# A change to a kernel

A Trainium2 kernel in raw Bass. Each change is traced through the code before it is run; then its result is given, and at the end why.

## The inputs

From the reference program:

~~~python
kernel_name = 'mk_perceiver_d1_seqx_r2_c8b27d'
~~~

The reference program's inputs, by name, type and shape:

~~~text
x: float32 [1, 512, 512]
ctx_1024: float32 [1, 8192, 512]
fside_BxSxS2_0: float32 [1, 512, 8192]
L0_xattn_Wq: float32 [512, 512]
L0_xattn_bq: float32 [512]
L0_xattn_Wk: float32 [512, 512]
L0_xattn_bk: float32 [512]
L0_xattn_Wv: float32 [512, 512]
L0_xattn_bv: float32 [512]
L0_xattn_beta_risk: float32 []
L0_xattn_beta_prio: float32 []
L0_xattn_beta_impl: float32 []
L0_attn_W_qkv: float32 [1536, 512]
L0_attn_b_qkv: float32 [1536]
L0_ffn_gate_w: float32 [8, 512]
L0_ffn_experts_gate_up: float32 [8, 1408, 512]
L0_ffn_experts_down: float32 [8, 512, 704]
L0_ffn_shared_gate_w: float32 [1408, 512]
L0_ffn_shared_up_w: float32 [1408, 512]
L0_ffn_shared_down_w: float32 [512, 1408]
L0_ffn_shared_expert_gate_w: float32 [1, 512]
~~~

## The kernel

This version passes the check below. Parts that the changes do not touch are left out, as marked.

~~~python
from contextlib import ExitStack
import concourse.bass as bass
from concourse import mybir
F32 = mybir.dt.float32
F32R = mybir.dt.float32r
ALU = mybir.AluOpType
ACT = mybir.ActivationFunctionType
AX_X = mybir.AxisListType.X
P = 128
D = 512
S = 512
T = 8192
KC = D // P
ST = S // P
CT = T // P
U = 4
E = 8
NI = 704
SH = 11
CH = 3
WIDE = (256, 256, 192)
HALF = NI - 5 * P
# ... lines 23 to 29 stand in the diff
HL = 3
# ... lines 31 to 38 left out
DOWN = tuple(reversed(range(ST)))
# ... lines 40 to 46 stand in the diff
        base = 16512
        def at(name, shape, dt, kb):
            return nc.alloc_sbuf_tensor_at(name, shape, dt, offset=base + int(kb * KB))
        def sem(name):
            return scope.enter_context(nc.semaphore(name))
        x = at("x", [P, ST, D], F32, 0)
        ident = at("ident", [P, P], F32, 8)
# ... lines 54 to 61 left out
        rstd = at("rstd", [P, ST], F32, 10.34375)
# ... lines 63 to 66 left out
        rinv = at("rinv", [P, ST], F32, 10.5)
# ... lines 68 to 80 stand in the diff
        diag_b = at("diag_b", [P, ST, P], F32, 28)
# ... lines 82 to 112 left out
        ln = at("ln", [P, ST, D], F32, 174)
# ... lines 114 to 136 left out
        raw_d = [at(f"raw_d{c}", [P, 2, D], F32, kb) for c, kb in enumerate((130, 134, 138))]
        wu_hi = [at(f"wu_hi{c}", [P, KC, 2 * WIDE[c]], F32R, kb) for c, kb in enumerate((142, 72, 90))]
# ... lines 139 to 151 stand in the diff
        l_hi = at("l_hi", [P, KC, S], F32R, 182)
        l_lo = at("l_lo", [P, KC, S], F32R, 190)
        gated_e = at("gated_e", [P, CH, 2 * P], F32, 56)
        hid_e = at("hid_e", [P, CH, 2 * P], F32, 60)
        hh_e = at("hh_e", [P, CH, 2 * P], F32R, 48)
        hl_e = at("hl_e", [P, CH, 2 * P], F32R, 52)
        cmp_gt = at("cmp_gt", [P, ST, E * E], F32, 64)
# ... lines 159 to 169 stand in the diff
        extra_from = at("extra_from", [P, E], F32, 151.3125)
        rank_of = at("rank_of", [P, CH, E], F32, 151.34375)
# ... lines 172 to 181 stand in the diff
        lgT = at("lgT", [P, S], F32, 202)
        before = at("before", [P, P], mybir.dt.bfloat16, 204)
# ... lines 184 to 190 stand in the diff
        wv_loaded, wqkv_loaded, bqkv_loaded, out_stored = sem("wv_loaded"), sem("wqkv_loaded"), sem("bqkv_loaded"), sem("out_stored")
# ... lines 192 to 216 left out
        sc_psum, nbias_ready, probs_ready, pT_psum, pT_ready, y_psum = sem("sc_psum"), sem("nbias_ready"), sem("probs_ready"), sem("pT_psum"), sem("pT_ready"), sem("y_psum")
# ... lines 218 to 229 stand in the diff
        down_hi_ready, down_lo_ready = sem("down_hi_ready"), sem("down_lo_ready")
        whi_ready, wlo_ready, g_psum, u_psum = sem("whi_ready"), sem("wlo_ready"), sem("g_psum"), sem("u_psum")
        silu_done, prod_done, hhi_ready, h_ready, down_done = sem("silu_done"), sem("prod_done"), sem("hhi_ready"), sem("h_ready"), sem("down_done")
        block = scope.enter_context(nc.Block())
        @block.sync
        def _(sp):
            for st in range(0, ST, 2):
                sp.dma_start(x[:, st, :], x_in[st * P:(st + 1) * P, :]).then_inc(x_loaded[st], 16)
            for k in range(0, KC, 2):
                sp.dma_start(wq[:, k, :], wq_in[:, k, :]).then_inc(wq_loaded[k], 16)
# ... lines 240 to 251 left out
            for s in range(R2):
                sp.dma_start(ring2[:, s, :, :], ctx_in[s]).then_inc(ring2_full[s], 16)
            refill1(CT // U // 2, CT // U)
            def refill2(first, last):
                with sp.Fori(first, last) as g:
                    for s in range(R2):
                        sp.wait_ge(lo2_ready, g * R2 + (s - R2 + 1))
                        sp.dma_start(ring2[:, s, :, :], ctx_in[g * R2 + s]).then_inc(ring2_full[s], 16)
            refill2(1, 4)
            sp.wait_ge(exp_done, 6)
# ... lines 262 to 290 stand in the diff
            extra = sp.value_load(more[0:1, 0:1], min_val=0, max_val=MORE)
            for m in range(MORE):
                with sp.If(extra > m):
                    load_unit(E + m, sp.value_load(which[0:1, m:m + 1], min_val=0, max_val=E - 1))
            for st in range(ST):
                sp.wait_ge(added, st + 1)
                sp.dma_start(out[st * P:(st + 1) * P, :], x[:, st, :]).then_inc(out_stored, 16)
            sp.wait_ge(out_stored, 16 * ST)
        @block.gpsimd
        def _(pool):
            steps = [0]
            def step(ins):
                steps[0] += 1
                ins.then_inc(pool_step, 1)
                pool.wait_ge(pool_step, steps[0])
# ... lines 306 to 310 left out
            step(pool.affine_select(out=causal[:, :], in_=causal[:, :], compare_op=ALU.is_ge, fill=NEG,
                                    base=0, pattern=[[-1, P]], channel_multiplier=1))
            step(pool.memset(lower[:, :], 1.0))
# ... lines 314 to 319 stand in the diff
                                   ALU.subtract).then_inc(wqlo_ready, 1)
            for k in range(0, KC, 2):
                pool.wait_ge(wkhi_ready, k // 2 + 1)
                pool.tensor_tensor(wk_lo[:, k:k + 2, :], wk[:, k:k + 2, :], wk_hi[:, k:k + 2, :].bitcast(F32),
                                   ALU.subtract).then_inc(wklo_ready, 1)
            with pool.Fori(0, CT // U) as g:
                for s in range(U):
                    pool.wait_ge(hi1_ready, g * U + (s + 1))
                    pool.tensor_tensor(c_lo[:, s % 2, :], ring1[:, s, 0, :], c_hi[:, s % 2, :].bitcast(F32),
                                       ALU.subtract).then_inc(lo1_ready, 1)
            def low_parts(n, slot, w_slot_):
                pool.wait_ge(whi_ready, n + 1)
                pool.tensor_tensor(w_lo[w_slot_][:, 0:2, :], raw[:, slot, 0:2, :], w_hi[w_slot_][:, 0:2, :].bitcast(F32),
                                   ALU.subtract).then_inc(wlo_ready, 1)
                pool.wait_ge(down_hi_ready, n + 1)
                pool.tensor_tensor(w_lo[w_slot_][:, 2, :], raw[:, slot, 2, :], w_hi[w_slot_][:, 2, :].bitcast(F32),
                                   ALU.subtract).then_inc(down_lo_ready, 1)
            low_parts(0, 0, 0)
            pool.wait_ge(y_psum, ST)
            pool.iota(slot_row[:, :], pattern=[[1, P]], base=0, channel_multiplier=0,
                      allow_small_or_imprecise_dtypes=True).then_inc(iota_ready, 1)
            pool.iota(token_row[:, :], pattern=[[1, S]], base=1, channel_multiplier=0,
# ... lines 342 to 349 stand in the diff
                act.dma_start(x[:, st, :], x_in[st * P:(st + 1) * P, :]).then_inc(x_loaded[st], 16)
# ... lines 351 to 353 left out
            act.dma_start(betas[:, :], betas_in.to_broadcast([P, 3])).then_inc(small_loaded, 16)
# ... lines 355 to 452 left out
            with act.Fori(LATE_FROM // R2, CT // 2 // R2) as g:
                for s in range(R2):
                    pair(g, s)
                    c = g * R2 + (s - LATE_FROM)
                    act.activation(late_h[:, c, :], late[:, c, :], ACT.Copy).then_inc(late_hi, 1)
            act.wait_ge(pv_done, CT // 2 + 2)
            act.dma_start(bqkv_b[:, :], bqkv_in.to_broadcast([P, D])).then_inc(bqkv_loaded, 16)
            for k in range(0, KC, 2):
# ... lines 461 to 467 stand in the diff
# ... lines 468 to 471 left out
            for st in range(ST):
                act.wait_ge(v_ready, st + 1)
                act.activation(v_hi[:, st, :], v32[:, st % 2, :], ACT.Copy).then_inc(v_hi_ready, 1)
            for j in range(2 * KC):
                act.wait_ge(qkv_psum, ST + j + 1)
                to = (aq_hi if j < KC else ak_hi)[:, j % KC, :]
                act.activation(to, ps[:, (4 + j) % 8, :], ACT.Identity, bias=cols[:, 8 + j:9 + j]).then_inc(qk2_ready, 1)
# ... lines 479 to 487 left out
            def shared_high(n):
                slot, w = n % RAW, n % HL
                act.wait_ge(down_done, n + (1 - HL + CREDIT))
                act.wait_ge(raw_full[slot], 16 * (n // RAW + 1))
                act.activation(w_hi[w][:, 0:2, :], raw[:, slot, 0:2, :], ACT.Copy).then_inc(whi_ready, 1)
                act.activation(w_hi[w][:, 2, :], raw[:, slot, 2, :], ACT.Copy).then_inc(down_hi_ready, 1)
            def silu(n):
                act.wait_ge(g_psum, n + 1)
                act.wait_ge(prod_done, n + (1 - 2 + CREDIT))
                act.activation(gated[:, n % 2, :], ps[:, n % 2, :], ACT.Silu).then_inc(silu_done, 1)
            def up_high(u, c):
# ... lines 499 to 522 stand in the diff
                               ACT.Copy).then_inc(xg_hi_ready, 1)
            def unit(u, first=False, last=False):
# ... lines 525 to 532 left out
                if not last:
                    up_high(u + 1, 1)
# ... lines 535 to 543 stand in the diff
                    down_high(u + 1, 0)
                    act.wait_ge(y_psum_e, u * CH + 2)
# ... lines 546 to 566 left out
            act.activation(lgT[0:E + 1, :], ps[0:E + 1, 4, :], ACT.Copy).then_inc(lgT_ready, 1)
# ... lines 568 to 574 stand in the diff
                    act.wait_ge(wb_psum, 1)
                    act.activation(wb[:, :], ps[:, 7, :], ACT.Copy).then_inc(wb_ready, 1)
                if n + 2 < SH:
# ... lines 578 to 580 left out
                if n == SH - 3:
                    act.wait_ge(down_lo_ready, 8)
                    up_high(0, 1)
# ... lines 584 to 590 stand in the diff
            act.wait_ge(down_done, 9 + CREDIT)
            down_high(0, 1)
            unit(0, first=True)
            act.wait_ge(more_ready, 1)
            final = act.value_load(more[0:1, 0:1], min_val=0, max_val=MORE) + (E - 1)
# ... lines 596 to 599 left out
        def _(pe):
# ... lines 601 to 603 left out
            def turn_ln(n, i, st, src, bank):
                pe.wait_ge(ln_ready, (n - 1) * ST + i + 1)
                for k in range(KC):
                    mm = pe.transpose(ps[:, bank + st, k * P:(k + 1) * P], src[:, st, k * P:(k + 1) * P],
                                      ident[:, :])
                mm.then_inc(lnT_psum, 1)
# ... lines 610 to 654 left out
            def scores(g, s, first=False):
                pe.wait_ge(hi1_ready, g * U + (s + 1))
                pe.wait_ge(att_ready, g * U + (s + 1))
                for k in range(KC):
                    hi = c_hi[:, s % 2, k * P:(k + 1) * P]
# ... lines 660 to 688 left out
            def add(a, b, s, opening=False, whole=None, scaled=False):
# ... lines 690 to 787 left out
# ... lines 788 to 794 stand in the diff
# ... lines 795 to 819 left out
            def down_shared(n):
# ... lines 821 to 823 left out
                for st in range(ST):
                    hi, lo = (h[:, n % 2, st * P:(st + 1) * P] for h in (h_hi, h_lo))
# ... lines 826 to 828 left out
                mm.then_inc(down_done, 1)
            def up(u, c):
                pe.wait_ge(xg_lo_ready, u + 1)
                pe.wait_ge(up_lo_ready, u * CH + (c + 1))
# ... lines 833 to 838 left out
# ... lines 839 to 870 stand in the diff
            def scatter(u, last=False):
                pe.wait_ge(back_ready, u + 1)
                pe.wait_ge(y_lo_ready, u + 1)
# ... lines 874 to 881 left out
            def unit(u, first=False, last=False):
                if not first:
                    pe.wait_ge(prod_e_done, u * CH)
                up(u, 0)
# ... lines 886 to 910 stand in the diff
                    down(u, 2)
                    scatter(u, last=True)
# ... lines 913 to 929 left out
            for n in range(SH):
                if 1 <= n < SH - 1:
# ... lines 932 to 942 stand in the diff
            pe.wait_ge(more_ready, 1)
            final = pe.value_load(more[0:1, 0:1], min_val=0, max_val=MORE) + (E - 1)
            with pe.Fori(1, final) as e:
# ... lines 946 to 948 left out
        def _(dve):
            steps = [0]
            def step(ins):
                steps[0] += 1
                ins.then_inc(dve_step, 1)
                dve.wait_ge(dve_step, steps[0])
# ... lines 955 to 993 left out
            for e in range(1, KC):
                ins = dve.scalar_tensor_tensor(out=qb[:, :], in0=ps[:, e, :], scalar=cols[:, 4 + e:5 + e], in1=qb[:, :],
# ... lines 996 to 1006 left out
            for st in range(ST):
                ins = dve.tensor_tensor(x[:, st, :], x[:, st, :], bv_b[:, :], ALU.add)
# ... lines 1009 to 1165 left out
            for j in range(2 * KC):
                dve.wait_ge(qk2_ready, j + 1)
                hi, lo = ((aq_hi, aq_lo) if j < KC else (ak_hi, ak_lo))
# ... lines 1169 to 1217 left out
            step(dve.tensor_scalar(ex[:, :, E], ex[:, :, E], 1.0, None, ALU.add))
            step(dve.reciprocal(gate_col[:, :], ex[:, :, E]))
# ... lines 1220 to 1226 stand in the diff
                                   ALU.mult))
            def hidden(n):
# ... lines 1229 to 1231 left out
                dve.wait_ge(down_done, n + (1 - 2 + CREDIT))
                h = hid32[:, p, :]
                dve.tensor_tensor(h, gated[:, p, :], ps[:, 2 + p, :], ALU.mult).then_inc(prod_done, 1)
                dve.wait_ge(prod_done, n + (1 + CREDIT))
# ... lines 1236 to 1240 left out
            def extra_units():
                dve.wait_ge(iota_ready, 3)
                for b in range(CH):
                    ins = dve.tensor_scalar(over[:, b, :], counts[:, ST * E:(ST + 1) * E], float((b + 1) * P), None, ALU.is_gt)
# ... lines 1245 to 1252 left out
                step(dve.tensor_tensor(rank_of[:, :, :], extra_from[:, :].unsqueeze(1).to_broadcast([P, CH, E]),
                                       slot_row[:, 0:CH].unsqueeze(2).to_broadcast([P, CH, E]), ALU.add))
                for m in range(MORE):
                    ins = dve.scalar_tensor_tensor(out=hot[:, m, :, :], in0=rank_of[:, :, :], scalar=float(m),
# ... lines 1257 to 1327 stand in the diff
                    dve.wait_ge(scattered, u)
                dve.tensor_scalar(back[:, :], token_row[:, :], info_s[:, 0:1], None, ALU.is_equal).then_inc(back_ready, 1)
            def output_low(u):
# ... lines 1331 to 1337 stand in the diff
                if not last:
# ... lines 1339 to 1345 stand in the diff
                product_e(u, 2)
# ... lines 1347 to 1360 stand in the diff
                if n == 0:
                    dve.wait_ge(place_psum, 1)
                    step(dve.tensor_copy(counts[:, :], ps[:, 5, 0:(ST + 1) * E]))
                    dve.sem_inc(counts_read, 1)
# ... lines 1365 to 1379 stand in the diff
                    dve.wait_ge(down_lo_ready, 9)
# ... lines 1381 to 1393 stand in the diff
                unit(e)
            unit(final, last=True)
            for st in range(ST):
                dve.wait_ge(out_psum, st + 1)
                dve.tensor_tensor(x[:, st, :], x[:, st, :], ps[:, 4 + st, :], ALU.add).then_inc(added, 1)
def kernel(x, ctx_1024, fside_BxSxS2_0, L0_xattn_Wq, L0_xattn_bq, L0_xattn_Wk, L0_xattn_bk, L0_xattn_Wv, L0_xattn_bv,
# ... lines 1400 to 1414 left out
    dn = np.asarray(L0_ffn_experts_down).transpose(0, 2, 1)
# ... lines 1416 to 1418 left out
    def tiles(gate_rows, up_rows, down_rows):
        return np.stack([turned(gate_rows), turned(up_rows), down_rows.reshape(-1, P, D)], axis=2)
    def sides(first, wide):
# ... lines 1422 to 1428 stand in the diff
        "stream1": stream1,
        "ctx_in": ctx.reshape(CT // 2, 2, P, D).transpose(0, 2, 1, 3),
        "wq_in": rows(np.asarray(L0_xattn_Wq).T),
        "wk_in": rows(L0_xattn_Wk),
        "wv_in": rows(np.asarray(L0_xattn_Wv).T),
        "wqkv_in": rows(np.asarray(L0_attn_W_qkv).T),
        "gate_in": rows(np.concatenate([np.asarray(L0_ffn_gate_w), np.asarray(L0_ffn_shared_expert_gate_w)]).T),
        "shared_in": tiles(np.asarray(L0_ffn_shared_gate_w), np.asarray(L0_ffn_shared_up_w),
# ... lines 1437 to 1445 stand in the diff
        "betas_in": np.stack([np.asarray(L0_xattn_beta_risk), np.asarray(L0_xattn_beta_prio),
                              np.asarray(L0_xattn_beta_impl)]).reshape(1, 3),
# ... lines 1448 to 1456 left out
~~~

## The check

Each version is built for the chip and then run in the instruction-level simulator with its race detector on. The run must end, and the outputs must be finite and agree with the reference within bounds. A version can fail by a data race, a semaphore race, a deadlock, NaN or inf, wrong values, a read of memory that it has not written, or a refusal by the build. The simulator fills memory that was never written with NaN and refuses most reads of bytes that still belong to an earlier tile.

## Change 1, to the kernel above

~~~diff
--- before.py
+++ after.py
@@ -23,7 +23,8 @@
 MORE = 7
 NU = E + MORE
 RAW = 6
-FAR = 1024.0
+ROW = D + 2
+TOK, WGT = D, D + 1
 EPS = 1e-5
 SCALE = float(D) ** -0.5
 NEG = -1.0e30
@@ -40,7 +41,7 @@
 SB = 4
 CREDIT = 3
 def perceiver_layer(nc, x_in, stream1, ctx_in, wq_in, wk_in, wv_in, wqkv_in, gate_in, shared_in, up_in,
-                    up_last_in, down_in, down_last_in, down_half_in,
+                    up_last_in, down_in,
                     cols_in, bv_in, bqkv_in, betas_in, out):
     with ExitStack() as scope:
         KB = 1024
@@ -68,13 +69,15 @@
         betas = at("betas", [P, 3], F32, 10.53125)
         lg = at("lg", [P, ST, E + 1], F32, 10.5625)
         ex = at("ex", [P, ST, E + 1], F32, 10.75)
-        wn = at("wn", [P, ST, NU], F32, 11)
+        wn = at("wn", [P, ST, E], F32, 11)
         rank = at("rank", [P, ST, E], F32, 11.25)
-        taken = at("taken", [P, ST, E], F32, 11.375)
         zero16 = at("zero16", [P, P], mybir.dt.bfloat16, 11.5)
-        place = at("place", [P, ST, NU + 1], F32, 11.75)
+        row32 = at("row32", [P, 2, ST], F32, 11.75)
+        row_of = at("row_of", [P, 2, ST], mybir.dt.int32, 11.78125)
+        weight_of = at("weight_of", [P, 2, ST], F32, 11.8125)
+        first_row = at("first_row", [P, E], F32, 11.84375)
+        extra_row = at("extra_row", [P, E], F32, 11.875)
         gate_col = at("gate_col", [P, ST], F32, 10.90625)
-        w_s = at("w_s", [P, 1], F32, 10.9375)
         qk_hi = at("qk_hi", [P, KC, S], F32R, 12)
         qk_lo = at("qk_lo", [P, KC, S], F32R, 20)
         runmax = at("runmax", [P, S], F32, 28)
@@ -139,13 +142,11 @@
         wu_lo = [at(f"wu_lo{c}", [P, KC, 2 * WIDE[c]], F32R, kb) for c, kb in enumerate((198, 80, 102))]
         wd_hi = [at(f"wd_hi{c}", [P, 2, D], F32R, kb) for c, kb in enumerate((96, 42, 16))]
         wd_lo = [at(f"wd_lo{c}", [P, 2, D], F32R, kb) for c, kb in enumerate((36, 12, 20))]
-        t_hi = at("t_hi", [P, ST, D], F32R, 152)
-        t_lo = at("t_lo", [P, ST, D], F32R, 160)
+        rows_n = at("rows_n", [P, ST, ROW], F32, 152)
         y_hi = at("y_hi", [P, D], F32R, 168)
         y_lo = at("y_lo", [P, D], F32R, 170)
         wb = at("wb", [P, S], F32, 172)
-        xgn = at("xgn", [P, D], F32, 174)
-        pick = at("pick", [P, ST, P], F32R, 176)
+        xgn = at("xgn", [P, ROW], F32, 174)
         back = at("back", [P, S], F32R, 178)
         xg_hi = at("xg_hi", [P, KC, P], F32R, 180)
         xg_lo = at("xg_lo", [P, KC, P], F32R, 190)
@@ -159,11 +160,13 @@
         cmp_ge = at("cmp_ge", [P, ST, E * E], F32, 65)
         token_row = at("token_row", [P, S], F32, 66)
         slot_row = at("slot_row", [P, P], F32, 68)
-        scratch = at("scratch", [P, ST, MORE, E], F32, 68.5)
+        chosen = at("chosen", [P, 2, ST, E], F32, 68.5)
+        carried = at("carried", [P, 2, ST, E], F32, 68.75)
+        in_extra = at("in_extra", [P, ST, E], F32, 69)
+        row_by = at("row_by", [P, ST, E], F32, 69.125)
+        which_e = at("which_e", [P, MORE, E], F32, 69.25)
         hot = at("hot", [P, MORE, CH, E], F32, 69.5)
-        blocks = at("blocks", [P, MORE, CH, E], F32, 70.25)
         token_col = at("token_col", [P, ST], F32, 71)
-        info = at("info", [P, ST, NU, 4], F32R, 150)
         counts = at("counts", [P, (ST + 1) * E], F32, 151)
         over = at("over", [P, CH, E], F32, 151.1875)
         extra_of = at("extra_of", [P, E], F32, 151.28125)
@@ -172,10 +175,9 @@
         hot_e = at("hot_e", [P, MORE, E], F32, 151.4375)
         which32 = at("which32", [P, MORE], F32, 151.65625)
         which = at("which", [P, MORE], mybir.dt.int32, 151.6875)
-        block_of = at("block_of", [P, MORE], F32, 151.71875)
         most = at("most", [P, 1], F32, 151.75)
         more = at("more", [P, 1], mybir.dt.int32, 151.78125)
-        info_s = at("info_s", [P, 4], F32, 151.8125)
+        info_s = at("info_s", [P, 2], F32, 151.8125)
         gate_diag = at("gate_diag", [P, ST, P], F32, 202)
         gate_hi = at("gate_hi", [P, KC, E + 1], F32R, 200)
         gate_lo = at("gate_lo", [P, KC, E + 1], F32R, 200.25)
@@ -184,7 +186,11 @@
         ones16 = at("ones16", [P, P], mybir.dt.bfloat16, 204.25)
         taken16 = at("taken16", [P, ST, E], mybir.dt.bfloat16, 204.5)
         nmr = at("nmr", [P, ST], F32, 204.75)
+        blank = at("blank", [P, ROW // 2], F32, 206)
+        slots = nc.dram_tensor("slots", (NU * P, ROW), F32, kind="Internal").ap()
         ps = scope.enter_context(nc.psum_tensor("ps", [P, 8, 512], F32))
+        def turned_hidden(c):
+            return ps[:, 3, c % 2 * 2 * P:(c % 2 + 1) * 2 * P]
         small_loaded = sem("small_loaded")
         wk_loaded = [sem(f"wk_loaded{h}") for h in range(2)]
         wq_loaded = [sem(f"wq_loaded{k}") for k in range(KC)]
@@ -218,12 +224,14 @@
         logit_psum, logit_ready, gexp_ready = sem("logit_psum"), sem("logit_ready"), sem("gexp_ready")
         taken_ready, place_psum, gate_ready, counts_read = sem("taken_ready"), sem("place_psum"), sem("gate_ready"), sem("counts_read")
         iota_ready, more_ready, wb_psum, wb_ready = sem("iota_ready"), sem("more_ready"), sem("wb_psum"), sem("wb_ready")
-        t_hi_ready, t_lo_ready, pick_ready, info_ready = sem("t_hi_ready"), sem("t_lo_ready"), sem("pick_ready"), sem("info_ready")
+        blank_ready, cleared, rows_ready, xg_full = sem("blank_ready"), sem("cleared"), sem("rows_ready"), sem("xg_full")
+        rows_out = [sem(f"rows_out{c}") for c in range(2)]
         up_full = [sem(f"up_full{c}") for c in range(CH)]
         dn_full = [sem(f"dn_full{c}") for c in range(CH)]
         up_hi_ready, up_lo_ready, dn_hi_ready, dn_lo_ready = sem("up_hi_ready"), sem("up_lo_ready"), sem("dn_hi_ready"), sem("dn_lo_ready")
-        gather_psum, xgn_ready, turned_psum, xg_hi_ready, xg_lo_ready = sem("gather_psum"), sem("xgn_ready"), sem("turned_psum"), sem("xg_hi_ready"), sem("xg_lo_ready")
-        info_read, slot_w_ready, back_ready = sem("info_read"), sem("slot_w_ready"), sem("back_ready")
+        dn_last_ready = sem("dn_last_ready")
+        turned_psum, xg_hi_ready, xg_lo_ready = sem("turned_psum"), sem("xg_hi_ready"), sem("xg_lo_ready")
+        info_read, back_ready = sem("info_read"), sem("back_ready")
         up_psum, silu_e_done, prod_e_done, hT_psum, hh_ready, hl_ready = sem("up_psum"), sem("silu_e_done"), sem("prod_e_done"), sem("hT_psum"), sem("hh_ready"), sem("hl_ready")
         y_psum_e, y_hi_ready, y_lo_ready, scattered = sem("y_psum_e"), sem("y_hi_ready"), sem("y_lo_ready"), sem("scattered")
         out_psum, added = sem("out_psum"), sem("added")
@@ -262,29 +270,42 @@
             sp.dma_start(late[:, 0:3 * KC, :], wqkv_in.rearrange("p k (j c) -> p (k j) c", c=D)).then_inc(wqkv_loaded, 16)
             sp.wait_ge(exp_done, 8)
             sp.dma_start(late[:, 3 * KC:LATE, :], wv_in).then_inc(wv_loaded, 16)
+            sp.wait_ge(blank_ready, 1)
+            for u in range(NU):
+                sp.dma_start(slots[u * P:(u + 1) * P, :].rearrange("p (h c) -> p h c", h=2),
+                             blank[:, :].unsqueeze(1).to_broadcast([P, 2, ROW // 2])).then_inc(cleared, 16)
             refill2(4, CT // 2 // R2)
             sp.wait_ge(late_lo, LATE)
             sp.wait_ge(sum_psum, 1)
             for n in range(RAW):
                 sp.dma_start(raw[:, n, :, :], shared_in[n]).then_inc(raw_full[n], 16)
+            def load_rows(u, first=False):
+                if not first:
+                    sp.wait_ge(turned_psum, u)
+                    sp.wait_ge(info_read, u)
+                sp.dma_start(xgn[:, :], slots[bass.ds(u * P, P), :]).then_inc(xg_full, 16)
             def load_unit(u, expert_, first=False):
                 for c in range(CH):
                     if not first:
                         sp.wait_ge(up_lo_ready, u * CH + (c + 1 - CH))
                     sp.dma_start(raw_u[c][:, :, :], up_in[expert_ * 2 + c] if c < 2 else up_last_in[expert_]).then_inc(up_full[c], 16)
+                if not first:
+                    load_rows(u)
                 for c in range(CH):
                     if not first:
-                        sp.wait_ge(dn_lo_ready, u * CH + (c + 1 - CH))
-                    if c < 2:
-                        sp.dma_start(raw_d[c][:, :, :], down_in[expert_ * 2 + c]).then_inc(dn_full[c], 16)
-                    else:
-                        sp.dma_start(raw_d[c][:, 0, :], down_last_in[expert_]).then_inc(dn_full[c], 16)
-                        sp.dma_start(raw_d[c][0:HALF, 1, :], down_half_in[expert_]).then_inc(dn_full[c], 16)
+                        if c < 2:
+                            sp.wait_ge(dn_lo_ready, u * 2 + (c + 1 - 2))
+                        else:
+                            sp.wait_ge(dn_last_ready, u)
+                    sp.dma_start(raw_d[c][:, :, :], down_in[expert_ * CH + c]).then_inc(dn_full[c], 16)
             sp.wait_ge(qkv_psum, ST + 2 * KC)
             load_unit(0, 0, first=True)
             for n in range(RAW, SH):
                 sp.wait_ge(down_lo_ready, n - RAW + 1)
                 sp.dma_start(raw[:, n % RAW, :, :], shared_in[n]).then_inc(raw_full[n % RAW], 16)
+            for c in range(2):
+                sp.wait_ge(rows_out[c], 16 * ST)
+            load_rows(0, first=True)
             with sp.Fori(1, E) as e:
                 load_unit(e, e)
             sp.wait_ge(more_ready, 1)
@@ -314,6 +335,7 @@
             low = lower[:, :].rearrange("p (e j) -> p e j", j=E)
             pool.affine_select(out=low, in_=low, compare_op=ALU.is_gt, fill=0.0,
                                base=0, pattern=[[1, E], [-1, E]], channel_multiplier=0).then_inc(consts_ready, 1)
+            pool.memset(blank[:, :], 0.0).then_inc(blank_ready, 1)
             for k in range(KC):
                 pool.wait_ge(wqhi_ready, k + 1)
                 pool.tensor_tensor(wq_lo[:, k, :], wq[:, k, :], wq_hi[:, k, :].bitcast(F32),
@@ -342,8 +364,30 @@
                       allow_small_or_imprecise_dtypes=True).then_inc(iota_ready, 1)
             pool.iota(token_col[:, :], pattern=[[P, ST]], base=1, channel_multiplier=1,
                       allow_small_or_imprecise_dtypes=True).then_inc(iota_ready, 1)
+            def scatter_rows(c):
+                pool.wait_ge(rows_ready, c + 1)
+                for st in range(ST):
+                    pool.indirect_dma_start(slots, bass.IndirectOffsetOnAxis(row_of[:, c, st:st + 1], 0),
+                                            rows_n[:, st, :], None).then_inc(rows_out[c], 16)
             for n in range(1, SH):
                 low_parts(n, n % RAW, n % HL)
+                if n == 5:
+                    pool.wait_ge(cleared, 16 * NU)
+                    scatter_rows(0)
+                if n == 8:
+                    scatter_rows(1)
+            def down_low(u, c):
+                pool.wait_ge(dn_hi_ready, u * CH + (c + 1))
+                pool.tensor_tensor(wd_lo[c][:, :, :], raw_d[c][:, :, :], wd_hi[c][:, :, :].bitcast(F32),
+                                   ALU.subtract).then_inc(dn_lo_ready, 1)
+            for c in range(2):
+                pool.wait_ge(down_done, 9 + c + CREDIT)
+                down_low(0, c)
+            pool.wait_ge(more_ready, 1)
+            final = pool.value_load(more[0:1, 0:1], min_val=0, max_val=MORE) + (E - 1)
+            with pool.Fori(1, final + 1) as e:
+                for c in range(2):
+                    down_low(e, c)
         @block.scalar
         def _(act):
             for st in range(1, ST, 2):
@@ -461,7 +505,8 @@
                 act.activation(cT_hi[:, k, :], ps[:, 4 + k, :], ACT.Copy).then_inc(cT_even, 1)
             def normal(n, i, st):
                 act.wait_ge(scale_ready, (n - 2) * ST + i + 1)
-                act.activation(ln[:, st, :], x[:, st, :], ACT.Identity, scale=rstd[:, st:st + 1],
+                to = ln[:, st, :] if n == 2 else rows_n[:, st, 0:D]
+                act.activation(to, x[:, st, :], ACT.Identity, scale=rstd[:, st:st + 1],
                                bias=nmr[:, st:st + 1]).then_inc(ln_ready, 1)
             for st in range(ST):
                 root(2, st, st)
@@ -499,24 +544,17 @@
                 act.wait_ge(up_full[c], u * 16 + 16)
                 act.activation(wu_hi[c][:, :, :], raw_u[c][:, :, :], ACT.Copy).then_inc(up_hi_ready, 1)
             def down_high(u, c):
-                act.wait_ge(dn_full[c], u * 32 + 32 if c == 2 else u * 16 + 16)
-                if c < 2:
-                    act.activation(wd_hi[c][:, :, :], raw_d[c][:, :, :], ACT.Copy).then_inc(dn_hi_ready, 1)
-                else:
-                    act.activation(wd_hi[c][:, 0, :], raw_d[c][:, 0, :], ACT.Copy)
-                    act.activation(wd_hi[c][0:HALF, 1, :], raw_d[c][0:HALF, 1, :], ACT.Copy).then_inc(dn_hi_ready, 1)
+                act.wait_ge(dn_full[c], u * 16 + 16)
+                act.activation(wd_hi[c][:, :, :], raw_d[c][:, :, :], ACT.Copy).then_inc(dn_hi_ready, 1)
             def silu_e(u, c):
                 act.wait_ge(up_psum, u * CH + (c + 1))
                 act.activation(gated_e[:, c, 0:WIDE[c]], ps[:, c % 2, 0:WIDE[c]], ACT.Silu).then_inc(silu_e_done, 1)
             def hidden_high(u, c):
                 act.wait_ge(hT_psum, u * CH + (c + 1))
-                act.activation(hh_e[:, c, :], ps[:, 3, 0:2 * P], ACT.Copy).then_inc(hh_ready, 1)
+                act.activation(hh_e[:, c, :], turned_hidden(c), ACT.Copy).then_inc(hh_ready, 1)
             def output_high(u):
                 act.wait_ge(y_psum_e, u * CH + CH)
                 act.activation(y_hi[:, :], ps[:, 2, :], ACT.Copy).then_inc(y_hi_ready, 1)
-            def gathered(u):
-                act.wait_ge(gather_psum, u + 1)
-                act.activation(xgn[:, :], ps[:, 1, :], ACT.Copy).then_inc(xgn_ready, 1)
             def gathered_high(u):
                 act.wait_ge(turned_psum, u + 1)
                 act.activation(xg_hi[:, :, :].rearrange("p k c -> p (k c)"), ps[:, 1, :],
@@ -535,9 +573,8 @@
                 silu_e(u, 2)
                 hidden_high(u, 1)
                 if not last:
+                    gathered_high(u + 1)
                     up_high(u + 1, 2)
-                    gathered(u + 1)
-                    gathered_high(u + 1)
                 hidden_high(u, 2)
                 if not last:
                     act.wait_ge(y_psum_e, u * CH + 1)
@@ -568,7 +605,6 @@
             act.wait_ge(logit_ready, 1)
             act.activation(ex[:, :, 0:E], lg[:, :, 0:E], ACT.Exp).then_inc(gexp_ready, 1)
             act.activation(ex[:, :, E], lg[:, :, E], ACT.Exp, scale=-1.0).then_inc(gexp_ready, 1)
-            act.activation(t_hi[:, :, :], ln[:, :, :], ACT.Copy).then_inc(t_hi_ready, 1)
             for n in range(SH):
                 silu(n)
                 if n == 0:
@@ -584,7 +620,6 @@
                 if n == SH - 2:
                     act.wait_ge(down_lo_ready, 10)
                     up_high(0, 2)
-            gathered(0)
             gathered_high(0)
             act.wait_ge(down_lo_ready, 11)
             down_high(0, 0)
@@ -788,7 +823,7 @@
             attend(ST - 1, DOWN[ST - 1])
             for n, st in enumerate(DOWN):
                 keep_warm(WARM3[n], st)
-                turn_ln(3, n, st, ln, 0)
+                turn_ln(3, n, st, rows_n, 0)
             keep_warm(WARM3[ST], 4)
             pe.wait_ge(gate_split, 1)
             pe.wait_ge(lnT_lo_ready, 3 * ST)
@@ -839,32 +874,24 @@
             def turn_hidden(u, c):
                 pe.wait_ge(prod_e_done, u * CH + (c + 1))
                 for t in range(2):
-                    mm = pe.transpose(ps[:, 3, t * P:(t + 1) * P], hid_e[:, c, t * P:(t + 1) * P], ident[:, :])
+                    mm = pe.transpose(turned_hidden(c)[:, t * P:(t + 1) * P], hid_e[:, c, t * P:(t + 1) * P], ident[:, :])
                 mm.then_inc(hT_psum, 1)
             def down(u, c):
                 pe.wait_ge(hl_ready, u * CH + (c + 1))
-                pe.wait_ge(dn_lo_ready, u * CH + (c + 1))
-                for t in range(2):
-                    rows_ = HALF if c == 2 and t == 1 else P
-                    hi, lo = (h[0:rows_, c, t * P:(t + 1) * P] for h in (hh_e, hl_e))
+                if c < 2:
+                    pe.wait_ge(dn_lo_ready, u * 2 + (c + 1))
+                else:
+                    pe.wait_ge(dn_last_ready, u + 1)
+                for t in range(2 if c < 2 else 1):
+                    hi, lo = (h[:, c, t * P:(t + 1) * P] for h in (hh_e, hl_e))
                     for i, (a, b) in enumerate(((hi, wd_hi), (hi, wd_lo), (lo, wd_hi))):
-                        mm = pe.matmul(ps[:, 2, :], a, b[c][0:rows_, t, :], start=(c == 0 and t == 0 and i == 0),
-                                       stop=(c == 2 and t == 1 and i == 2))
+                        mm = pe.matmul(ps[:, 2, :], a, b[c][:, t, :], start=(c == 0 and t == 0 and i == 0), stop=False)
+                if c == 2:
+                    pe.matmul(ps[:, 2, :], hh_e[:, 2, P:2 * P], wd_hi[2][:, 1, :], start=False, stop=False)
+                    mm = pe.matmul(ps[:, 2, :], hl_e[0:HALF, 2, P:2 * P], wd_hi[2][0:HALF, 1, :], start=False, stop=True)
                 mm.then_inc(y_psum_e, 1)
-            def slot_info(u):
-                pe.wait_ge(pick_ready, u + 1)
-                for st in range(ST):
-                    pe.matmul(ps[:, 3, 2 * P:2 * P + 4], pick[:, st, :],
-                              info[:, st, bass.ds(u, 1), :].rearrange("p a c -> p (a c)"),
-                              start=(st == 0), stop=(st == ST - 1))
-            def gather(u):
-                for st in range(ST):
-                    for part in (t_hi, t_lo):
-                        mm = pe.matmul(ps[:, 1, :], pick[:, st, :], part[:, st, :], start=(st == 0 and part is t_hi),
-                                       stop=(st == ST - 1 and part is t_lo))
-                mm.then_inc(gather_psum, 1)
             def turn_gathered(u):
-                pe.wait_ge(xgn_ready, u + 1)
+                pe.wait_ge(xg_full, u * 16 + 16)
                 for k in range(KC):
                     mm = pe.transpose(ps[:, 1, k * P:(k + 1) * P], xgn[:, k * P:(k + 1) * P], ident[:, :])
                 mm.then_inc(turned_psum, 1)
@@ -886,25 +913,14 @@
                 if not first:
                     down(u - 1, 2)
                 up(u, 1)
-                if first:
-                    pe.wait_ge(info_read, 1)
                 turn_hidden(u, 0)
                 if not first:
                     scatter(u - 1)
                 up(u, 2)
-                pe.wait_ge(hl_ready, u * CH + 1)
-                if not last:
-                    slot_info(u + 1)
                 turn_hidden(u, 1)
                 if not last:
-                    gather(u + 1)
-                if not first:
-                    pe.wait_ge(y_lo_ready, u)
+                    turn_gathered(u + 1)
                 down(u, 0)
-                if not last:
-                    turn_gathered(u + 1)
-                    pe.wait_ge(info_read, u + 2)
-                pe.wait_ge(hl_ready, u * CH + 2)
                 turn_hidden(u, 2)
                 down(u, 1)
                 if last:
@@ -932,11 +948,6 @@
                     up_shared(n + 1)
                 if n == SH - 2:
                     pe.wait_ge(prod_done, SH - 1 + CREDIT)
-                    pe.wait_ge(t_lo_ready, 1)
-                    pe.wait_ge(info_ready, 1)
-                    slot_info(0)
-                    gather(0)
-                if n == SH - 1:
                     turn_gathered(0)
                 down_shared(n)
             unit(0, first=True)
@@ -1220,7 +1231,6 @@
             dve.tensor_tensor(gate_diag[:, :, :], ident[:, :].unsqueeze(1).to_broadcast([P, ST, P]),
                               gate_col[:, :].unsqueeze(2).to_broadcast([P, ST, P]), ALU.mult).then_inc(gate_ready, 1)
             dve.tensor_scalar(taken16[:, :, :], rank[:, :, :], 2.0, None, ALU.is_lt).then_inc(taken_ready, 1)
-            step(dve.tensor_scalar(taken[:, :, :], rank[:, :, :], 2.0, None, ALU.is_lt))
             step(dve.tensor_reduce(rowsum[:, :], ex[:, :, 0:E], AX_X, ALU.add))
             step(dve.reciprocal(rinv[:, :], rowsum[:, :]))
             step(dve.tensor_tensor(wn[:, :, 0:E], ex[:, :, 0:E], rinv[:, :].unsqueeze(2).to_broadcast([P, ST, E]),
@@ -1257,71 +1267,67 @@
                                                    in1=over[:, :, :], op0=ALU.is_equal, op1=ALU.mult)
                 step(ins)
                 step(dve.tensor_reduce(hot_e[:, :, :], hot[:, :, :, :].rearrange("p m b e -> p m e b"), AX_X, ALU.add))
-                step(dve.tensor_tensor(scratch[:, 0, :, :], hot_e[:, :, :],
+                step(dve.tensor_tensor(which_e[:, :, :], hot_e[:, :, :],
                                        slot_row[:, 0:E].unsqueeze(1).to_broadcast([P, MORE, E]), ALU.mult))
-                step(dve.tensor_reduce(which32[:, :], scratch[:, 0, :, :], AX_X, ALU.add))
+                step(dve.tensor_reduce(which32[:, :], which_e[:, :, :], AX_X, ALU.add))
                 step(dve.tensor_copy(which[:, :], which32[:, :]))
                 dve.sem_inc(more_ready, 1)
-            def places():
-                for b in range(CH):
-                    ins = dve.tensor_scalar(blocks[:, :, b, :], hot[:, :, b, :], float((b + 1) * P), None, ALU.mult)
+            def slot_rows():
+                in_unit = counts[:, 0:ST * E].rearrange("p (t e) -> p t e", e=E)
+                dve.tensor_scalar(first_row[:, :], slot_row[:, 0:E], float(P), None, ALU.mult)
+                dve.tensor_scalar(extra_row[:, :], extra_from[:, :], float(P), float(P * (E - 1)), ALU.mult, ALU.add)
+                step(dve.tensor_scalar(in_extra[:, :, :], in_unit, float(P), None, ALU.is_ge))
+                step(dve.tensor_tensor(extra_row[:, :], extra_row[:, :], first_row[:, :], ALU.subtract))
+                dve.tensor_tensor(row_by[:, :, :], in_unit, first_row[:, :].unsqueeze(1).to_broadcast([P, ST, E]), ALU.add)
+                step(dve.tensor_tensor(in_extra[:, :, :], in_extra[:, :, :],
+                                       extra_row[:, :].unsqueeze(1).to_broadcast([P, ST, E]), ALU.mult))
+                step(dve.tensor_tensor(row_by[:, :, :], row_by[:, :, :], in_extra[:, :, :], ALU.add))
+                for c in range(2):
+                    dve.scalar_tensor_tensor(out=carried[:, c, :, :], in0=rank[:, :, :], scalar=float(c),
+                                             in1=wn[:, :, :], op0=ALU.is_equal, op1=ALU.mult)
+                    ins = dve.scalar_tensor_tensor(out=chosen[:, c, :, :], in0=rank[:, :, :], scalar=float(c),
+                                                   in1=row_by[:, :, :], op0=ALU.is_equal, op1=ALU.mult)
                 step(ins)
-                step(dve.tensor_reduce(block_of[:, :], blocks[:, :, :, :].rearrange("p m b e -> p m (b e)"), AX_X, ALU.add))
-                dve.memset(place[:, :, NU:NU + 1], 0.0)
-                step(dve.scalar_tensor_tensor(out=place[:, :, 0:E], in0=counts[:, 0:ST * E].rearrange("p (t e) -> p t e", e=E),
-                                              scalar=FAR, in1=taken[:, :, :], op0=ALU.subtract, op1=ALU.mult))
-                step(dve.tensor_scalar(place[:, :, 0:E], place[:, :, 0:E], FAR, None, ALU.add))
-            def unit_tables():
-                for table in (place, wn):
-                    step(dve.tensor_tensor(scratch[:, :, :, :], table[:, :, 0:E].unsqueeze(2).to_broadcast([P, ST, MORE, E]),
-                                           hot_e[:, :, :].unsqueeze(1).to_broadcast([P, ST, MORE, E]), ALU.mult))
-                    step(dve.tensor_reduce(table[:, :, E:NU], scratch[:, :, :, :], AX_X, ALU.add))
-                step(dve.tensor_tensor(place[:, :, E:NU], place[:, :, E:NU],
-                                       block_of[:, :].unsqueeze(1).to_broadcast([P, ST, MORE]), ALU.subtract))
-                dve.tensor_scalar(info[:, :, :, 3], wn[:, :, :], 0.0, None, ALU.mult)
-                dve.tensor_copy(info[:, :, :, 0], token_col[:, :].unsqueeze(2).to_broadcast([P, ST, NU]))
-                step(dve.tensor_copy(info[:, :, :, 1], wn[:, :, :]))
-                dve.tensor_tensor(info[:, :, :, 2], wn[:, :, :], info[:, :, :, 1].bitcast(F32),
-                                  ALU.subtract).then_inc(info_ready, 1)
-            def picks(u, after=None):
-                if after is not None:
-                    dve.wait_ge(gather_psum, after)
-                dve.tensor_tensor(pick[:, :, :], slot_row[:, :].unsqueeze(1).to_broadcast([P, ST, P]),
-                                  place[:, :, bass.ds(u, 1)].to_broadcast([P, ST, P]), ALU.is_equal).then_inc(pick_ready, 1)
+                dve.tensor_reduce(weight_of[:, :, :], carried[:, :, :, :], AX_X, ALU.add)
+                step(dve.tensor_reduce(row32[:, :, :], chosen[:, :, :, :], AX_X, ALU.add))
+                step(dve.tensor_copy(row_of[:, :, :], row32[:, :, :]))
+                dve.tensor_copy(rows_n[:, :, TOK], token_col[:, :])
+                dve.tensor_copy(rows_n[:, :, WGT], weight_of[:, 0, :]).then_inc(rows_ready, 1)
+            def second_weight():
+                dve.wait_ge(rows_out[0], 16 * ST)
+                dve.tensor_copy(rows_n[:, :, WGT], weight_of[:, 1, :]).then_inc(rows_ready, 1)
             def up_low(u, c):
                 dve.wait_ge(up_hi_ready, u * CH + (c + 1))
                 dve.tensor_tensor(wu_lo[c][:, :, :], raw_u[c][:, :, :], wu_hi[c][:, :, :].bitcast(F32),
                                   ALU.subtract).then_inc(up_lo_ready, 1)
-            def down_low(u, c):
-                dve.wait_ge(dn_hi_ready, u * CH + (c + 1))
-                if c < 2:
-                    dve.tensor_tensor(wd_lo[c][:, :, :], raw_d[c][:, :, :], wd_hi[c][:, :, :].bitcast(F32),
-                                      ALU.subtract).then_inc(dn_lo_ready, 1)
-                else:
-                    dve.tensor_tensor(wd_lo[c][:, 0, :], raw_d[c][:, 0, :], wd_hi[c][:, 0, :].bitcast(F32), ALU.subtract)
-                    dve.tensor_tensor(wd_lo[c][0:HALF, 1, :], raw_d[c][0:HALF, 1, :],
-                                      wd_hi[c][0:HALF, 1, :].bitcast(F32), ALU.subtract).then_inc(dn_lo_ready, 1)
+            def down_last_low(u):
+                dve.wait_ge(dn_hi_ready, u * CH + CH)
+                dve.tensor_tensor(wd_lo[2][:, 0, :], raw_d[2][:, 0, :], wd_hi[2][:, 0, :].bitcast(F32), ALU.subtract)
+                dve.tensor_tensor(wd_hi[2][HALF:P, 1, :], raw_d[2][HALF:P, 1, :],
+                                  wd_hi[2][HALF:P, 1, :].bitcast(F32), ALU.subtract).then_inc(dn_last_ready, 1)
             def gathered_low(u):
                 dve.wait_ge(xg_hi_ready, u + 1)
                 dve.tensor_tensor(xg_lo[:, :, :].rearrange("p k c -> p (k c)"), ps[:, 1, :],
                                   xg_hi[:, :, :].bitcast(F32).rearrange("p k c -> p (k c)"),
                                   ALU.subtract).then_inc(xg_lo_ready, 1)
             def read_info(u, first=False):
+                dve.wait_ge(xg_full, u * 16 + 16)
                 if not first:
                     dve.wait_ge(back_ready, u)
-                dve.tensor_copy(info_s[:, :], ps[:, 3, 2 * P:2 * P + 4]).then_inc(info_read, 1)
-            def slot_weight(u):
-                dve.wait_ge(info_read, u + 1)
-                dve.tensor_tensor(w_s[:, :], info_s[:, 1:2], info_s[:, 2:3], ALU.add).then_inc(slot_w_ready, 1)
-                dve.wait_ge(slot_w_ready, u + 1)
+                    dve.wait_ge(prod_e_done, u * CH)
+                dve.tensor_copy(info_s[:, :], xgn[:, TOK:ROW]).then_inc(info_read, 1)
             def product_e(u, c):
                 dve.wait_ge(silu_e_done, u * CH + (c + 1))
                 w = WIDE[c]
-                dve.scalar_tensor_tensor(out=hid_e[:, c, 0:w], in0=gated_e[:, c, 0:w], scalar=w_s[:, 0:1],
-                                         in1=ps[:, c % 2, w:2 * w], op0=ALU.mult, op1=ALU.mult).then_inc(prod_e_done, 1)
+                h, g_, u_ = hid_e[:, c, 0:w], gated_e[:, c, 0:w], ps[:, c % 2, w:2 * w]
+                ins = dve.scalar_tensor_tensor(out=h, in0=g_, scalar=info_s[:, 1:2], in1=u_, op0=ALU.mult, op1=ALU.mult)
+                if w < 2 * P:
+                    ins = dve.scalar_tensor_tensor(out=hid_e[:, c, w:2 * P], in0=g_[:, P:w], scalar=info_s[:, 1:2],
+                                                   in1=u_[:, P:w], op0=ALU.mult, op1=ALU.mult)
+                ins.then_inc(prod_e_done, 1)
             def hidden_low(u, c):
                 dve.wait_ge(hh_ready, u * CH + (c + 1))
-                dve.tensor_tensor(hl_e[:, c, :], ps[:, 3, 0:2 * P], hh_e[:, c, :].bitcast(F32),
+                dve.tensor_tensor(hl_e[:, c, :], turned_hidden(c), hh_e[:, c, :].bitcast(F32),
                                   ALU.subtract).then_inc(hl_ready, 1)
             def way_back(u, first=False):
                 if not first:
@@ -1331,7 +1337,7 @@
                 dve.wait_ge(y_hi_ready, u + 1)
                 dve.tensor_tensor(y_lo[:, :], ps[:, 2, :], y_hi[:, :].bitcast(F32), ALU.subtract).then_inc(y_lo_ready, 1)
             def unit(u, first=False, last=False):
-                slot_weight(u)
+                dve.wait_ge(info_read, u + 1)
                 product_e(u, 0)
                 if not first:
                     output_low(u - 1)
@@ -1339,7 +1345,7 @@
                     up_low(u + 1, 0)
                 product_e(u, 1)
                 hidden_low(u, 0)
-                down_low(u, 2)
+                down_last_low(u)
                 way_back(u, first)
                 if not last:
                     up_low(u + 1, 1)
@@ -1347,14 +1353,10 @@
                 hidden_low(u, 1)
                 if not last:
                     read_info(u + 1)
+                    gathered_low(u + 1)
                     up_low(u + 1, 2)
-                    picks(u + 2, u + 2)
-                    gathered_low(u + 1)
                 hidden_low(u, 2)
-                if not last:
-                    down_low(u + 1, 0)
-                    down_low(u + 1, 1)
-                else:
+                if last:
                     output_low(u)
             for n in range(SH):
                 hidden(n)
@@ -1365,15 +1367,9 @@
                 if n == 1:
                     extra_units()
                 if n == 2:
-                    places()
-                if n == 3:
-                    unit_tables()
-                    dve.wait_ge(t_hi_ready, 1)
-                    dve.tensor_tensor(t_lo[:, :, :], ln[:, :, :], t_hi[:, :, :].bitcast(F32),
-                                      ALU.subtract).then_inc(t_lo_ready, 1)
-                if n == SH - 6:
-                    dve.wait_ge(info_ready, 1)
-                    picks(0)
+                    slot_rows()
+                if n == 6:
+                    second_weight()
                 if n == SH - 4:
                     up_low(0, 0)
                 if n == SH - 3:
@@ -1381,13 +1377,8 @@
                     up_low(0, 1)
                 if n == SH - 2:
                     up_low(0, 2)
-            dve.wait_ge(gather_psum, 1)
             read_info(0, first=True)
-            picks(1)
             gathered_low(0)
-            down_low(0, 0)
-            dve.wait_ge(down_done, 10 + CREDIT)
-            down_low(0, 1)
             unit(0, first=True)
             final = dve.value_load(more[0:1, 0:1], min_val=0, max_val=MORE) + (E - 1)
             with dve.Fori(1, final) as e:
@@ -1422,7 +1413,7 @@
         t = np.concatenate([gu[:, first:first + wide], gu[:, NI + first:NI + first + wide]], axis=1)
         return t.reshape(E, 2 * wide, KC, P).transpose(0, 3, 2, 1)
     up = np.stack([sides(0, WIDE[0]), sides(WIDE[0], WIDE[1])], axis=1)
-    down = dn[:, :4 * P].reshape(E, 2, 2, P, D).transpose(0, 1, 3, 2, 4)
+    down = np.concatenate([dn, dn[:, 5 * P:]], axis=1).reshape(E, CH, 2, P, D).transpose(0, 1, 3, 2, 4)
     b_qkv = np.asarray(L0_attn_b_qkv)
     given = {
         "x_in": np.asarray(x)[0],
@@ -1437,9 +1428,7 @@
                            np.asarray(L0_ffn_shared_down_w).T),
         "up_in": up.reshape(2 * E, P, KC, 2 * WIDE[0]),
         "up_last_in": sides(2 * WIDE[0], WIDE[2]),
-        "down_in": down.reshape(2 * E, P, 2, D),
-        "down_last_in": dn[:, 4 * P:5 * P],
-        "down_half_in": dn[:, 5 * P:],
+        "down_in": down.reshape(CH * E, P, 2, D),
         "cols_in": np.concatenate([columns(L0_xattn_bq), columns(L0_xattn_bk), columns(b_qkv[:2 * D])], axis=1),
         "bv_in": np.asarray(L0_xattn_bv).reshape(1, D),
         "bqkv_in": b_qkv[2 * D:].reshape(1, D),
~~~

### Trace

1. Hunks in order, contents only.
- Constants: `FAR` goes, `ROW = D + 2` = 514, `TOK`, `WGT` come. Two down inputs go.
- SBUF 11 to 12 KB: `wn` shrinks, `row32`, `row_of`, `weight_of`, `first_row`, `extra_row` arrive.
- `rows_n` at 152 replaces `t_hi`/`t_lo`; `xgn` is 514 wide at 174; `pick`, `info` go; `chosen`, `carried`, `in_extra`, `row_by`, `which_e` at 68.5 to 69.5; `blank` at 206; DRAM `slots`.
- PSUM bank 3: `turned_hidden(c)` uses columns 0:256 for c = 0, 2 and 256:512 for c = 1.
- Semaphores: `blank_ready`, `cleared`, `rows_ready`, `rows_out[2]`, `xg_full`, `dn_last_ready`.
- SP clears `slots`, loads `xgn` per unit and one down piece per c. Pool scatters and makes `wd_lo[0]`, `wd_lo[1]`.
- ACT: `normal` writes `rows_n`; `gathered` goes. PE: `slot_info` and `gather` go, with three `hl_ready` waits, two `info_read` waits and one `y_lo_ready` wait.
- DVE: `slot_rows`, `second_weight`, `down_last_low`, second product, changed order. Host: `down` has duplicated last rows.

2. Space. `zero16` is 256 B, 11.5 to 11.75. `row32`, `row_of`, `weight_of`, `first_row`, `extra_row` are 32 B each, ending at 11.90625, below `qk_hi` at 12. `chosen` 256 B ends 68.75, `carried` 69, `in_extra` 69.125, `row_by` 69.25, `which_e` (224 B) 69.469, below `hot` at 69.5. `rows_n` is 8224 B, ending just past 160, below 168. `xgn` is 2056 B, ending below `back` at 178. `blank` is 1028 B: base 16512 + 206·1024 = 227456, end 228484, under 224 KiB = 229376. Earlier tenants at 152 are in left-out lines.

3. Are the row numbers right? Plain rows are `e*128 + place`. For place at least 128, the row is `(extra_from + 7)*128 + place`. Unit E+m with m = extra_from + b holds places from (b+1)·128, so its row is (8 + extra_from + b)·128 + place − (b+1)·128, the same number. Maximum row stays below 15·128. Each token writes once per choice, so rows within one scatter are distinct.

4. Same-engine hazards in `slot_rows`. `extra_row` is written before the `step` on `in_extra`, which holds DVE until that later instruction completes. Each later read follows a `step`: `in_extra` product, `row_by`, `chosen`, `row32`, `row_of`. The `WGT` copy increments `rows_ready` after the `TOK` copy in the same FIFO.

5. Scatter ordering. Pool waits `cleared` 240 = 16·15 before the first scatter, and `rows_ready` 1, given at DVE n = 2. `second_weight` waits `rows_out[0]` at 64, the full four DMAs, before overwriting `WGT`; only then does `rows_ready` reach 2. SP waits for both `rows_out` at 64 before `load_rows(0)`. Each of these DMA waits is on a full total.

6. Could this stall? DVE at n = 6 needs Pool past `low_parts(5)`; that needs `down_done` only for early n, and `rows_ready` 1 came at n = 2. Pool after `low_parts(8)` needs `rows_ready` 2, from DVE n = 6, which requires no later Pool part. No cycle.

7. `xgn` reuse. `load_rows(u)` waits `turned_psum` u and `info_read` u, so both readers of unit u−1 are finished. PE and DVE wait `xg_full` at 16u+16. For u = 1, SP needs `turned_psum` 1 and `info_read` 1, both before unit 0. `read_info(u+1)` follows `product_e(u, 2)` and waits `prod_e_done` 3(u+1) and `back_ready` u+1, so `info_s` is free. Unused slots hold token 0 and weight 0, while `token_row` starts at 1.

8. Split last down piece. HALF = 64. Host rows 640:704 appear twice. DVE turns partitions 64:128 of `wd_hi[2]` t = 1 into the low part; `hid_e[:, 2, 192:256]` repeats columns 128:192, so the 128-row matmul gives hi·hi + hi·lo and the 64-row one gives lo·hi. All operands of the in-place subtraction start at partition 64. Values hold. `dn_last_ready` u+1 orders PE after both DVE instructions.

9. Pool's `down_low`: `dn_hi_ready` 3u+c+1 follows ACT's wait on `y_psum_e` 3(u−1)+c+1, so PE has finished reading `wd_lo[c]` of the previous unit. The loop `Fori(1, final + 1)` covers the final unit.

10. Bank 1: `turn_gathered(u+1)` follows `turn_hidden(u, 1)`, whose wait on `prod_e_done` 3u+2 ends the bank's readers. For unit 0, `prod_done` of n = 9 does so. Then `up` waits `xg_lo_ready`. Clean.

11. Bank 3 by bytes. c = 2 overwrites columns 0:256 after `down(u, 0)` waited `hl_ready` 3u+1. c = 0 of unit u+1 comes after `down(u, 2)`, which waited 3u+3. c = 1 comes after `down(u, 1)`. No bytes overlap unordered.

12. Bank 3 by bank: who orders `turn_hidden(u, 1)` against the readers of c = 0? The removed line was `pe.wait_ge(hl_ready, u * CH + 1)`. Now PE runs `turn_hidden(u, 0)`, `scatter(u-1)`, `up(u, 2)`, `turn_hidden(u, 1)`. The printed waits are `back_ready` u, `y_lo_ready` u, `xg_lo_ready` u+1, `up_lo_ready` 3u+3, and `prod_e_done` 3u+2. On DVE the order is `product_e(u, 1)`, then `hidden_low(u, 0)`. At u = 0: `prod_e_done` = 2 releases PE into bank 3 columns 256:512, exactly as DVE may read `ps[:, 3, 0:256]` in `hidden_low(0, 0)`. None of those waits follows that read.

13. The same with c = 2: `turn_hidden(u, 2)` lost its wait on `hl_ready` 3u+2. `down(u, 0)` waits only 3u+1, and `prod_e_done` 3u+3 comes from `product_e(u, 2)`, before `hidden_low(u, 1)` on DVE. So PE writes 0:256 while ACT or DVE reads 256:512. ACT's `hidden_high(u, 1)` can likewise read beside DVE's `hidden_low(u, 0)`.

14. Does disjointness of columns rescue it? The Trainium skill's PSUM page says a TensorE write and a ScalarE or VectorE read of one bank and quadrant collide even at disjoint columns. All 128 partitions are used on both sides. The earlier code also held `turn_hidden(u, 2)` behind `info_read`, though `info` columns 512/2 onward were disjoint from 0:256. That is a bank-level guard, now gone.

15. Forecast. Arithmetic, scatter and buffer reuse hold in the printed lines. The unguarded sharing of bank 3 occurs in unit 0 and every unit after it, through left-out `up` lines that could hold another wait but have no evident cause to wait for `hl_ready`. A bank conflict is the expected first failure; a check by bytes alone would let it through.

Verdict before the run: it fails with a data race (chance of passing: 40 in 100).

### Result

The version failed with a data race.

~~~text
PsumBankConflict: PSUM bank conflict (core 0): PE WRITE(ps) and the earlier Activation READ(ps) both use PSUM bank 3, partitions 0-31, and nothing orders them: the earlier instruction is Activation instruction #302 and engine PE is only synchronized with Activation instructions through #301.
Prior Instruction I-1781 : ACT Activation wait:S[hT_psum]>=1 out=[dt.float32r@hh_e_174_set:[[768, 128], [1, 256]]] in=[dt.float32@ps_set+1536:[[4096, 128], [1, 256]], 0, 1, 0] func=ActivationFunctionType.Copy  update:S[hh_ready]++1
Current Instruction I-3710 :  PE Matmult wait:S[prod_e_done]>=2 out=[dt.float32@ps_set+1792:[[4096, 128], [1, 128]]] in=[dt.float32@ident_50_set:[[128, 128], [1, 128]], dt.float32@hid_e_173_set+256:[[768, 128], [1, 128]]] start_tensor_calc=True stop_tensor_calc=True is_transpose=True tile_size=(128, 128) tile_position=(0, 0) 
~~~

## Trying a fix

Steps 12 and 13 found it: the PE write at ps+1792, released by prod_e_done 2, is turn_hidden(0, 1); the earlier Activation read of ps+1536 is hidden_high(0, 0). Restoring both dropped hl_ready waits orders ACT and DVE reads before each next bank-3 write.

~~~diff
--- before.py
+++ after.py
@@ -918,8 +918,10 @@
                     scatter(u - 1)
                 up(u, 2)
+                pe.wait_ge(hl_ready, u * CH + 1)
                 turn_hidden(u, 1)
                 if not last:
                     turn_gathered(u + 1)
                 down(u, 0)
+                pe.wait_ge(hl_ready, u * CH + 2)
                 turn_hidden(u, 2)
                 down(u, 1)
~~~

Each hl_ready increment follows hh_ready, so it covers both bank-3 readers, and it also keeps ACT's next read behind DVE's previous one. The next unit's first turn is held by down(u - 1, 2). No cycle appears: up(u, 1) and up(u, 2) precede the matching waits, and DVE reads unit u + 1's row only after hidden_low(u, 1). The remaining risk is a later fault hidden by this one, perhaps in left-out lines. Chance of passing: 84 in 100.

The patched version passed the check.

The run passed, so the two `hl_ready` waits close the reported conflict and no second fault showed behind it; the patched version was not run on a chip. The patch cures the fault and keeps the change. It gives up the overlap of one chunk's transpose with ACT's and DVE's reads of the chunk before, an overlap that the column halves seemed to allow but the bank rule forbids. The two waits were tested together, so neither is proven alone.

## Why change 1 failed

The rule comes from the Trainium skill's PSUM page: a TensorE write against a ScalarE or VectorE read of one bank and quadrant collides even at disjoint columns. Before the change, the two deleted PE waits on `hl_ready` guarded the bank, and with it the columns that every chunk then shared. If write and read overlap in time, a chip raises `PSUM_COLLISION` and the reader mostly gets wrong data (not run for this kernel).

The trace in hindsight. Steps 12 and 14 decided it: the lost `hl_ready` guard and the bank-level rule. Step 1 is false in "three `hl_ready` waits": the diff removes two, `u * CH + 1` and `u * CH + 2`. Step 12 spelled out DVE's `hidden_low(0, 0)`, while the message names ACT's earlier read of the same columns; its question about "the readers of c = 0" covers both. The c = 2 and ACT-beside-DVE cases of step 13 were not reported by the run, and the two waits of the patched version order both. Step 15's doubt about the left-out `up` lines is settled for the reported pair: nothing there orders it. Steps 2 and 15 leaned on left-out lines.

To carry over. When a change splits a PSUM bank into column halves and drops the wait that guarded its reuse, check every two accesses by different engines, two reads included, by bank and quadrant, not by column.
